# A change to a kernel

A Trainium2 kernel in raw Bass. Each change is traced through the code before it is run; then its result is given, and at the end why.

## The inputs

The reference program's inputs, by name, type and shape:

~~~text
x: float32 [3125, 256]
src: int32 [53125]
dst: int32 [53125]
L0_gnn_W1: float32 [256, 1024]
L0_gnn_b1: float32 [1024]
L0_gnn_g1: float32 [1024]
L0_gnn_beta1: float32 [1024]
L0_gnn_W2: float32 [1024, 512]
L0_gnn_b2: float32 [512]
L0_gnn_g2: float32 [512]
L0_gnn_beta2: float32 [512]
L0_gnn_W3: float32 [512, 256]
L0_gnn_b3: float32 [256]
L0_gnn_g3: float32 [256]
L0_gnn_beta3: float32 [256]
L0_mix_w_qkv: float32 [768, 256, 5]
L0_mix_bn_gamma: float32 [768]
L0_mix_bn_beta: float32 [768]
L0_mix_w_dw: float32 [768, 1, 5]
L0_mix_w_pw: float32 [768, 32, 1]
L0_mix_w_res: float32 [256, 512, 1]
L0_mix_b_res: float32 [256]
L0_ffn_attention_mask: float32 [8, 1, 1, 128]
L0_ffn_wr: float32 [256, 1]
L0_ffn_br: float32 [1]
L0_ffn_w1: float32 [256, 1024]
L0_ffn_b1: float32 [1024]
L0_ffn_w2: float32 [1024, 256]
L0_ffn_b2: float32 [256]
~~~

## The kernel

This version passes the check below. Parts that the changes do not touch are left out, as marked.

~~~python
from contextlib import ExitStack
import numpy as np
import concourse.bass as bass
from concourse import mybir
F32 = mybir.dt.float32
F16 = mybir.dt.float16
BF16 = mybir.dt.bfloat16
I32 = mybir.dt.int32
ALU = mybir.AluOpType
ACT = mybir.ActivationFunctionType
AX = mybir.AxisListType.X
N = 3125
E = 53125
P = 125
T = N // P
G = 5
D = 256
D1, D2, D3 = 1024, 512, 256
CW = G * P + 1
CH = CW // 2
NC = T // G
EC = 512
ER = -(-E // EC)
EQ = 4
HALO = 40
EW = EC + 2 * HALO
NWIN = -(-E // HALO)
EB = 32
# ... lines 29 to 33 left out
SHIFTS = 10
ROUNDS_EQ = HALO // SHIFTS
EQW = EC + HALO
KSEL = N // 2 - 1
EPS = 1e-5
F16_TOP = 32000.0
X_SCALE = 2048.0
BALL = float(np.float32(1.0 - 1e-5))
RMAX = float(np.arctanh(np.float64(np.float32(1.0 - 1e-5))))
ROUND = 1.5 * 2 ** 23
NT = 6
# ... lines 45 to 48 left out
RING = 4
XHAT = 256.0
HEAD = 5
LOOPS = (T - HEAD) // RING
FANNED = P // 16 * 16
# ... lines 54 to 65 stand in the diff
AFTER = {name: n + 1 for names in (ACT_MILESTONES, DVE_MILESTONES) for n, name in enumerate(names)}
class Steps:
    def __init__(self, eng, sem):
        self.eng, self.sem, self.base, self.k = eng, sem, 0, 0
    def did(self, ins):
        ins.then_inc(self.sem, 1)
        self.k += 1
    def settle(self):
        self.eng.wait_ge(self.sem, self.base + self.k)
    def enter(self, i, per):
        self.outer, self.per = self.k, per
        self.base, self.k = i * per + self.outer, 0
    def leave(self, times):
        assert self.k == self.per, (self.k, self.per)
        self.base, self.k = 0, self.outer + times * self.per
def free(ap, offset, dims):
    return bass.AP(ap.tensor, ap.offset + offset, [list(ap.ap[0])] + [list(d) for d in dims])
# ... lines 83 to 85 left out
def _build(ctx, nc, a, out, scratch):
    counts_dram, w_dram = scratch["counts"], scratch["w"]
    def sb(name, shape, dt):
        return ctx.enter_context(nc.sbuf_tensor(name, shape, dt))
    sems = {}
    def sem(name):
        if name not in sems:
            sems[name] = ctx.enter_context(nc.semaphore(name))
        return sems[name]
    def milestone(name):
        return sem("act_milestones" if name in ACT_MILESTONES else "dve_milestones")
    psum = ctx.enter_context(nc.psum_tensor("psum", [128, 8, 512], F32))
    rows = sb("rows", [128, T * D], F32)
    acc = sb("acc", [128, T * D], F32)
    big = sb("big", [128, 12800], F32)
# ... lines 101 to 104 left out
    scr = sb("scr", [128, 15328], F32)
    ident = sb("ident", [128, 128], F32)
    ones = sb("ones", [128, 128], F32)
    ident16 = sb("ident16", [128, 128], F16)
# ... lines 109 to 111 left out
    def take(region, n):
        t = {"scr": scr, "col": col, "wm": wm, "big": big}[region]
        o = at[region]
        at[region] = o + n
        assert at[region] <= t.shape[1], (region, at[region])
        return t[:, o:o + n]
    x_rows = rows[:P, :].rearrange("p (t d) -> p t d", t=T)
    x2 = rows[:P, :].bitcast(F16).rearrange("p (t h d) -> p t h d", t=T, h=2)
    accv = acc[:P, :].rearrange("p (t d) -> p t d", t=T)
    zv = accv
# ... lines 122 to 141 left out
    wq = take("wm", 2 * 768).rearrange("p (k n) -> p k n", k=2)
    wp = take("wm", NT * 128).rearrange("p (m n) -> p m n", m=NT)
    wres = take("wm", 4 * D).rearrange("p (k n) -> p k n", k=4)
    b1r, b2r, b3r = wm[:P, 0:1024], wm[:P, 1024:1536], wm[:P, 1536:1792]
    g3r, be3r = wm[:P, 1792:2048], wm[:P, 2048:2304]
    fb2r, wrr = wm[:P, 2304:2560], wm[:P, 2560:2816]
# ... lines 148 to 150 left out
    xbuf = take("scr", G * D)[:P].rearrange("p (t d) -> p t d", t=G)
    gram = take("scr", 512).rearrange("p (k n) -> p k n", k=2)
# ... lines 153 to 155 left out
    gw = scr[:, 0:2 * 768].rearrange("p (k n) -> p k n", k=2)
# ... lines 157 to 161 left out
    esrc = take("scr", EW)[:ER]
    ekey = take("scr", EW)[:ER]
    edp = take("scr", EW)[:ER]
    edt = take("scr", EW)[:ER]
    wkey = take("scr", EW)[:ER]
    fwd = take("scr", EC)[:ER]
# ... lines 168 to 188 stand in the diff
    nT16[1] = take("scr", 2 * CW)
    nT16 = [x.bitcast(F16).rearrange("p (n c) -> p n c", n=4) for x in nT16]
    be2w = take("scr", 512)[:P]
    at["scr"] = 0
    pre = [take("scr", 1024)[:P] for _ in range(2)]
    xT = take("scr", 8 * P).rearrange("p (k q) -> p k q", k=8)
# ... lines 195 to 212 left out
    stats = c_(T * 6)[:P].rearrange("p (t s) -> p t s", t=T)
    mv = c_(T * 2)[:P].rearrange("p (t s) -> p t s", t=T)
    rstd, dinv, ca, cb, cc, cd = (c_(T)[:P] for _ in range(6))
    dx, d2in, d2out, d3in, d3out = (c_(T)[:P] for _ in range(5))
    st2 = c_(12)[:P].rearrange("p (a s) -> p a s", a=2)
    st3, st4, mv3, mv4 = c_(6)[:P], c_(6)[:P], c_(2)[:P], c_(2)[:P]
    rs3, rs4, root3, root4 = (c_(1)[:P] for _ in range(4))
    mv2, rs2, root2 = c_(2)[:P], c_(1)[:P], c_(1)[:P]
# ... lines 221 to 228 stand in the diff
    ss1 = c_(4)
    bound = c_(8)
    w1_scale, w1_back, gw2_scale, gw2_back = (c_(1) for _ in range(4))
    y_scale, y_back, h2_scale = (c_(T)[:P] for _ in range(3))
# ... lines 233 to 238 left out
    flagf, flagi = c_(1), c_(1).bitcast(I32)
    wv, brc = (c_(T)[:P] for _ in range(2))
# ... lines 241 to 243 left out
    group_of, least_tile = c_(1)[:ER], c_(1)[:ER]
    tiles25 = c_(T)
# ... lines 246 to 252 stand in the diff
        return psum[:p, b, o:o + n]
    def turned(b, n):
        return psum[:, b, :].bitcast(F16)[:, 0:n * (P + 1)].rearrange("p (n q) -> p n q", n=n)[:, :, 0:P]
    def pair(i, p=128):
        return psum[:p, 2 * i:2 * i + 2, 0:CH]
# ... lines 258 to 269 left out
    def _(sp):
        def load(dst, src, name):
            sp.dma_start(dst, src).then_inc(sem(name), 16)
# ... lines 273 to 289 left out
        sp.wait_ge(sem("blocks_cleared"), 1)
        for b in range(4):
            load(wp[32 * b:32 * b + 32, :, 32 * b:32 * b + 32], a["wpw"][b], "mixw_loaded")
        for dst, name in ((g1c, "g1"), (be1c, "be1"), (fb1c, "fb1"), (g2c, "g2"), (be2c, "be2")):
# ... lines 294 to 296 left out
        sp.wait_ge(milestone("flag_ready"), AFTER["flag_ready"])
        far = sp.value_load(flagi[0:1, 0:1], min_val=0, max_val=1)
        with sp.If(far > 0):
            with sp.Fori(1, NWIN) as w:
                for side in (0, 1):
                    sp.wait_ge(sem("window_used"), w * 2 + (side - 1))
                    for dst, name in ((esrc_i, "src_pad"), (edst_i, "dst_pad")):
                        o = PADE - HALO + (w * HALO if side == 0 else w * (-HALO))
                        sp.dma_start(dst, bass.AP(a[name].tensor, o, [[EC, ER], [1, EW]])).then_inc(
# ... lines 306 to 313 stand in the diff
            sp.wait_ge(sem("landed"), groups)
        def fetch(t, s):
            load_rows(ring[s], counts_dram[t].rearrange("p (t q) -> p t q", t=T), f"ring_loaded{s}")
        def fetch_x(t, s):
            sp.dma_start(xslot[s], xd[:, bass.ds(t, 1), :].rearrange("p o d -> p (o d)")).then_inc(
                sem(f"xslot{s}_loaded"), 16)
        for layer in range(3):
            base = layer * T
            for t in range(HEAD):
                if base + t >= RING:
                    sp.wait_ge(sem("agg_done"), base + t - RING + 1)
                if layer == 0:
# ... lines 326 to 337 stand in the diff
                    sp.wait_ge(sem("fx_done"), 1)
                    fetch_x(t, 0)
            if layer == 1:
                sp.wait_ge(sem("h2_done"), T)
                load(f1, a["f1"].rearrange("(k p) n -> p k n", p=128), "ffnw_loaded")
                load(f2, a["f2"].rearrange("(k p) n -> p k n", p=128), "ffnw_loaded")
            with sp.Fori(0, LOOPS) as i:
                for k in range(HEAD, HEAD + RING):
                    sp.wait_ge(sem("agg_done"), i * RING + (base + k - RING + 1))
# ... lines 347 to 349 left out
                    if layer == 0:
                        sp.wait_ge(sem("fx_done"), i * RING + (k - RING + 1))
                        fetch_x(i * RING + k, k % RING)
        sp.wait_ge(milestone("router_done"), AFTER["router_done"])
        sp.wait_ge(sem("agg_done"), 3 * T)
        sp.dma_start(w_dram.rearrange("(p t) -> p t", t=T), wv).then_inc(sem("w_stored"), 16)
        sp.wait_ge(sem("w_stored"), 16)
        load_rows(wall, bass.AP(w_dram.tensor, 0, [[0, P], [1, N]]), "wall_loaded")
        od = out.rearrange("(t p) d -> p t d", p=P)
        with sp.Fori(0, NC) as i:
            sp.wait_ge(sem("final_done"), i * G + G)
            for lo, hi in PARTS_OF_ROWS:
                sp.dma_start(od[lo:hi, bass.ds(i * G, G), :], accv[lo:hi, bass.ds(i * G, G), :]).then_inc(
                    sem("stored"), 16)
        sp.wait_ge(sem("stored"), ROWS_IN * NC)
    @block.gpsimd
    def _(pool):
        done = Steps(pool, sem("pool_steps"))
        pool.memset(wb[:P, 0:3072], 0.0).then_inc(sem("zi_ready"), 1)
        pool.memset(eps, EPS).then_inc(sem("eps_ready"), 1)
        done.did(pool.memset(pool_pause, 0.0))
        pool.memset(eps_x, EPS / XHAT ** 2).then_inc(sem("eps_ready"), 1)
        pool.memset(wp[:, :, :], 0.0).then_inc(sem("blocks_cleared"), 1)
        done.did(pool.memset(ident[:, :], 0.0))
        done.did(pool.memset(ones[:, :], 1.0))
        done.did(pool.memset(kones[:, :], 0.0))
        done.settle()
        pool.affine_select(out=ident[:, :], in_=ident[:, :], compare_op=ALU.not_equal, fill=1.0, base=0,
                           pattern=[[-1, 128]], channel_multiplier=1).then_inc(sem("ident_ready"), 1)
        pool.wait_ge(sem("ident_ready"), 1)
# ... lines 380 to 386 stand in the diff
        pool.iota(group_of, pattern=[[0, 1]], base=0, channel_multiplier=1,
                  allow_small_or_imprecise_dtypes=True).then_inc(sem("iota_ready"), 1)
        pool.wait_ge(sem("ident_ready"), 2)
        pool.memset(free(zT, P * G, [[NC * CW, 2], [CW, NC], [1, 1]]), 0.0).then_inc(sem("ident_ready"), 1)
        pool.wait_ge(sem("ident_ready"), 3)
        pool.wait_ge(sem("zi_ready"), 1)
        pool.tensor_copy(zi[:, (T - 1) * P:T * P], ident[:P, 0:P]).then_inc(sem("zi_ready"), 1)
        pool.wait_ge(sem("counts_cleared"), ROWS_IN * T)
        pool.wait_ge(milestone("edges_ready"), AFTER["edges_ready"])
        pool.wait_ge(milestone("value_kept"), AFTER["value_kept"])
# ... lines 397 to 412 left out
        pool.wait_ge(sem("k_done"), 4 * NC)
        pool.memset(tri[:, :], 0.0).then_inc(sem("tri"), 1)
        pool.wait_ge(sem("tri"), 1)
        pool.affine_select(out=tri[:, :], in_=tri[:, :], compare_op=ALU.is_ge, fill=1.0, base=0,
                           pattern=[[-1, 128]], channel_multiplier=1).then_inc(sem("tri"), 1)
        pool.wait_ge(sem("rows1_ready"), T)
        pool.memset(free(nT16[1], P * G, [[CW, 4], [1, 1]]), 0.0).then_inc(sem("npad_done"), 1)
# ... lines 420 to 426 stand in the diff
        pool.wait_ge(milestone("fscale_done"), AFTER["fscale_done"])
        pieces = [(wa[:, c * 512:(c + 1) * 512], f1s[:, c], 0) for c in range(4)]
        pieces += [(wb[:, c * 512:(c + 1) * 512], f2s[:, c], 1) for c in range(4)]
        for c, (raw, kept, which) in enumerate(pieces):
# ... lines 431 to 435 left out
            pool.tensor_tensor(kept[:, 1, :], temp, kept[:, 0, :], ALU.subtract).then_inc(sem("fpiece_done"), 1)
            pool.wait_ge(sem("fpiece_done"), c + 1)
        def stage_rows(c):
# ... lines 439 to 445 left out
            pool.tensor_tensor(stage16[c % 2][:, 1], stage, stage16[c % 2][:, 0], ALU.subtract).then_inc(
# ... lines 447 to 466 left out
        done.did(dve.scalar_tensor_tensor(out=key, in0=esrc, scalar=float(N), in1=edp,
                                          op0=ALU.mult, op1=ALU.add))
        done.settle()
        done.did(dve.scalar_tensor_tensor(out=key, in0=est, scalar=float(P * (N - 1)), in1=key,
                                          op0=ALU.mult, op1=ALU.add))
        done.did(dve.scalar_tensor_tensor(out=edp, in0=edt, scalar=-float(P), in1=edp, op0=ALU.mult, op1=ALU.add))
# ... lines 473 to 483 left out
    def _(dve):
        done = Steps(dve, sem("dve_steps"))
        def layernorm_stats(src, width, n, t):
# ... lines 487 to 491 left out
            dve.bn_aggr(mv2, st2[:, 0:parts, :]).then_inc(sem(f"var{n}_done"), 1)
# ... lines 493 to 504 left out
        done.did(dve.scalar_tensor_tensor(out=bwd, in0=mid, scalar=float(N), in1=bwd, op0=ALU.is_lt, op1=ALU.mult))
        done.settle()
        done.did(dve.tensor_tensor(fwd, fwd, bwd, ALU.max))
        done.settle()
        dve.tensor_reduce(flagf[:ER], fwd, AX, ALU.max).then_inc(milestone("flag_part"), 1)
        dve.wait_ge(sem("flag_sum"), 1)
# ... lines 511 to 516 stand in the diff
                dve.wait_ge(sem("alike_used"), r - 1)
            dve.tensor_tensor(alike[r % 2], free(ekey, 0, [[0, SHIFTS], [1, EQW]]),
# ... lines 519 to 531 stand in the diff
                for side in (0, 1):
                    fs = sem("far_steps")
                    per = KEY_STEPS + 3 * (EC // EB)
                    inner = Steps(dve, fs)
                    inner.base = w * (2 * per) + (side - 2) * per
# ... lines 537 to 547 left out
        done.did(dve.scalar_tensor_tensor(out=bwd, in0=bwd, scalar=2.0e7, in1=free(ekey, HALO, [[1, EC]]),
                                          op0=ALU.mult, op1=ALU.add))
        done.settle()
        dve.tensor_scalar(bwd, bwd, 2.0e7, None, ALU.min).then_inc(milestone("index_ready"), 1)
        dve.scalar_tensor_tensor(out=fwd, in0=fwd, scalar=1.0, in1=self_, op0=ALU.add, op1=ALU.add).then_inc(
# ... lines 553 to 556 left out
        dve.tensor_copy(eidx[:, :].rearrange("p (r g) -> p r g", g=EQ), at_r).then_inc(milestone("edges_ready"), 1)
# ... lines 558 to 560 left out
        done.did(dve.tensor_scalar(group_of, group_of, ROUND, ROUND, ALU.add, ALU.subtract))
        done.settle()
        done.did(dve.tensor_scalar(group_of, group_of, 1.0, None, ALU.add))
        done.settle()
        dve.tensor_scalar(reach, tiles25[:ER], least_tile, group_of, ALU.is_ge, ALU.mult).then_inc(
# ... lines 566 to 655 stand in the diff
        last.then_inc(milestone("wp_done"), 1)
        dve.wait_ge(sem("bnsum_done"), 1)
        dve.tensor_scalar(tmp6, bank(3, 128, NT), 1.0 / N, None, ALU.mult).then_inc(milestone("bnvar_done"), 1)
        done.did(dve.tensor_scalar(bnt, bank(3, 128, NT, 16), 1.0 / N, None, ALU.mult))
        done.settle()
        dve.wait_ge(milestone("bnroot_done"), AFTER["bnroot_done"])
        done.did(dve.reciprocal(tmp6, tmp6))
        done.settle()
        done.did(dve.tensor_tensor(bns, tmp6, bng, ALU.mult))
        done.settle()
# ... lines 666 to 672 stand in the diff
        for L, width in ((0, D1), (1, D2)):
            o = 3 * L
# ... lines 675 to 689 left out
        for back, scale, src in ((w1_back, w1_scale, w1_back), (gw2_back, gw2_scale, bound[:, 1:2])):
# ... lines 691 to 719 left out
        for c in range(NC):
            hT = hTs[c % 2]
            for m in range(NT):
                dve.wait_ge(sem("s_done"), c * NT + (m + 1))
# ... lines 724 to 746 left out
                dve.tensor_tensor(q, q, tdiv, ALU.mult).then_inc(sem("o_done"), 1)
                dve.wait_ge(sem("o_done"), c * 4 + (n + 1))
# ... lines 749 to 755 stand in the diff
            done.settle()
            for j in range(G):
                t = c * G + j
                dve.tensor_tensor(x2[:, t, 1, :], xbuf[:, j, :], x2[:, t, 0, :], ALU.subtract).then_inc(
# ... lines 760 to 773 left out
        done.did(dve.tensor_scalar(f4, f4, BALL, None, ALU.min))
# ... lines 775 to 781 stand in the diff
            dve.tensor_scalar(hbuf[:, 0:width], bank(7, P, width), scale[:, bass.ds(t, 1)], None,
                              ALU.mult).then_inc(sem(f"hbuf{layer}_done"), 1)
            dve.wait_ge(sem(f"hi{layer}_done"), t + 1)
            dve.tensor_tensor(tile[:, t, 1, :], hbuf[:, 0:width], tile[:, t, 0, :], ALU.subtract).then_inc(
                sem(f"lo{layer}_done"), 1)
        def sum_rows(t, b):
# ... lines 788 to 791 left out
            dve.tensor_tensor(y16[:, 1, :], ysum, y16[:, 0, :], ALU.subtract).then_inc(sem("ylo_done"), 1)
# ... lines 793 to 796 left out
        def rows2_sum(t):
            dve.wait_ge(sem("h2_done"), t + 1)
            dve.wait_ge(sem("lo2_done"), t)
            dve.tensor_tensor(hbuf, bank(7, P, D2), be2w, ALU.add).then_inc(sem("hbuf2_done"), 1)
# ... lines 801 to 843 left out
        def step2(t, b, first=False, last=False):
# ... lines 845 to 875 left out
        def step3(t, b, first=False):
# ... lines 877 to 907 left out
        done.did(dve.reciprocal(g_scale, g_back))
        done.did(dve.tensor_tensor(out_back, g_back, f_back[:, 1:2], ALU.mult))
        dve.reciprocal(f_scale, f_back).then_inc(milestone("fscale_done"), 1)
        STEP3 = 10
        dve.wait_ge(sem("be3_added"), T)
        dve.wait_ge(sem("lo3_done"), T)
        for t in range(HEAD):
            step3(t, t % 2, first=t == 0)
        with dve.Fori(0, LOOPS) as i:
# ... lines 917 to 922 left out
        dve.tensor_scalar(wv, wv, brc[:, 0:1], None, ALU.add).then_inc(milestone("router_done"), 1)
        dve.wait_ge(milestone("router_done"), AFTER["router_done"])
        dve.tensor_scalar(pref, wv, -1.0, None, ALU.mult).then_inc(milestone("negw_done"), 1)
        def count_above(t):
            dve.wait_ge(sem("wall_loaded"), ROWS_IN)
# ... lines 928 to 930 left out
        def take_y(t):
            dve.wait_ge(sem("ypart_done"), t // G * 8 + 8)
            dve.scalar_tensor_tensor(out=x_rows[:, t, :], in0=accumulator(t % G), scalar=out_back[:P],
                                     in1=fb2r, op0=ALU.mult, op1=ALU.add).then_inc(sem("yffn_evac"), 1)
# ... lines 935 to 1002 left out
        dve.wait_ge(sem("xn2_added"), NC)
# ... lines 1004 to 1011 left out
    def _(act):
# ... lines 1013 to 1020 stand in the diff
        act.wait_ge(milestone("ratio2_done"), AFTER["ratio2_done"])
        act.activation(cb, cb, ACT.Sqrt, scale=float(D)).then_inc(milestone("norm_done"), 1)
# ... lines 1023 to 1039 stand in the diff
        for c in range(4):
            done.settle()
            done.did(act.activation(junk, wa[:, c * 512:(c + 1) * 512], ACT.Square, accum_out=ss1[:, c:c + 1]))
        for L, (w, nk, width, g, be) in enumerate(((w2, 8, D2, g1c, be1c), (w3, 4, D3, g2c, be2c))):
            o = 8 * L
            for k in range(nk):
# ... lines 1046 to 1049 left out
                done.did(act.activation(junk[:, 0:width], w[:, k, :], ACT.Square, scale=g[:, k:k + 1],
                                        accum_out=ssg[:, o + k:o + k + 1]))
# ... lines 1052 to 1057 stand in the diff
        done.did(act.activation(w1_back, bank(6, 128, 1, 22), ACT.Sqrt))
        act.activation(bound[:, 0:6], bank(6, 128, 6, 16), ACT.Sqrt).then_inc(milestone("bounds_read"), 1)
        act.wait_ge(milestone("bn_done"), AFTER["bn_done"])
        act.preload_act_table(ACT.Sqrt)
        def square(src, c, k):
            if c * 12 + k >= 3:
                act.wait_ge(sem("nc_done"), c * 12 + k - 2)
            dst = sq[:, k % 3, :]
            act.activation(halves(dst) if k >= NT else dst, src, ACT.Square).then_inc(sem("sq_done"), 1)
        def hidden(c, m):
            hT = hTs[c % 2]
            act.wait_ge(sem("qkv_done"), c * NT + (m + 1))
            if m == 0 and c >= 2:
                act.wait_ge(sem("res_done"), (c - 1) * G)
            act.activation(halves(hT[:, m, :]), pair(m % 2), ACT.Relu, scale=bns[:, m:m + 1],
                           bias=bnt[:, m:m + 1]).then_inc(sem("h_done"), 1)
            act.wait_ge(sem("h_done"), c * NT + (m + 1))
# ... lines 1075 to 1108 left out
        def turn_in(t, k_tiles, g, be, layer):
            act.wait_ge(sem(f"trx{layer}_done"), t + 1)
            act.wait_ge(sem(f"h{layer}_done"), t)
            for k in range(k_tiles):
                last = act.activation(xT[:, k, :], bank(5 + k // 4, 128, P, (k % 4) * P), ACT.Identity,
                                      scale=g[:, k:k + 1], bias=be[:, k:k + 1])
# ... lines 1115 to 1152 left out
        def step1(t, b, before=2):
# ... lines 1154 to 1180 left out
        def step2(t, b, first=False, last=False):
# ... lines 1182 to 1194 left out
        step2(T, 1, last=True)
        def turned_rows(c, n):
            tiles = ROUNDS[n]
            act.wait_ge(sem("tr_done"), c * 3 + n + 1)
            dst = free(nT16[c % 2], tiles[0] * P, [[P, len(tiles)], [CW, 4], [1, P]])
# ... lines 1200 to 1234 left out
        for c in range(NC):
            for m in range(8):
# ... lines 1237 to 1240 left out
                act.activation(halves(gtemp[q % GR]), inner(m), ACT.Gelu_apprx_tanh, scale=hid_back,
                               bias=fb1c[:, m:m + 1]).then_inc(sem("gelu_done"), 1)
# ... lines 1243 to 1246 left out
                if m % 4 and c >= 1 and passes < 2 * ACT_COUNTS:
                    t = T - ACT_COUNTS + passes // 2
                    act.wait_ge(sem("wall_loaded"), ROWS_IN)
# ... lines 1250 to 1259 left out
    def _(pe):
        def mm(o, l, r, start, stop):
            return pe.matmul(o, l, r, start=start, stop=stop)
        pe.wait_ge(sem("ident_ready"), 3)
# ... lines 1264 to 1293 stand in the diff
                for j in range(4):
                    last = pe.transpose(bank(4 + k, 128, P, j * P), zv[:, G * c + j, k * 128:(k + 1) * 128],
                                        ident[:P, 0:P])
                last.then_inc(sem("trz_done"), 1)
            pe.wait_ge(sem("z_done"), G * c + 5)
            pe.wait_ge(sem("zT_done"), 3 * c)
# ... lines 1300 to 1336 stand in the diff
            for k in range(2):
                last = mm(bank(3, 128, 1, 16 + m), wq[:, k, m * 128:(m + 1) * 128], zcol[:, k:k + 1],
# ... lines 1339 to 1378 left out
            last.then_inc(sem("qkv_done"), 1)
# ... lines 1380 to 1398 left out
                last.then_inc(sem("s_done"), 1)
# ... lines 1400 to 1460 left out
        def loads(layer, k, i):
            first = ROWS_IN * ((layer * T + k) // RING + 1)
# ... lines 1463 to 1512 left out
        def step1(t, k, i, before=2):
# ... lines 1514 to 1529 left out
        def step2(t, k, i, first=False):
# ... lines 1531 to 1660 left out
~~~

## The check

Each version is built for the chip and then run in the instruction-level simulator with its race detector on. The run must end, and the outputs must be finite and agree with the reference within bounds. A version can fail by a data race, a semaphore race, a deadlock, NaN or inf, wrong values, a read of memory that it has not written, or a refusal by the build. The simulator fills memory that was never written with NaN and refuses most reads of bytes that still belong to an earlier tile. The race detector takes semaphore waits and drains, with what follows from them, as order. Queue order serves between TensorE's matmuls and transposes, except in the row-tile case below; on another engine it does not order a compute instruction's write after an earlier compute instruction's read, whatever the distance. It also counts as data races, when nothing orders them, two engines on one PSUM bank and 32-partition quadrant, reads included; two matmuls from different row tiles of one tiling mode into one bank and quadrant; and two Pool instructions in which different Q7 cores both read or both write the same 16 partitions, the cores being counted from each operand's start partition. A wait on an engine's compute instruction covers its earlier compute instructions. Most reads of SBUF or PSUM bytes last written under another tensor's name are refused, padding included.

## Change 1, to the kernel above

~~~diff
--- before.py
+++ after.py
@@ -54,12 +54,13 @@
 PARTS_OF_ROWS = ((0, FANNED), (FANNED, P))
 ROWS_IN = 16 * len(PARTS_OF_ROWS)
 ACT_MILESTONES = (
-    "ident16_ready", "value_kept", "xroot_done", "norm_done", "log_done", "zrow_done", "droot_done", "bnroot_done",
+    "ident16_ready", "xroot_done", "norm_done", "log_done", "value_kept", "zrow_done", "droot_done", "bnroot_done",
     "bounds_read", "n4root_done", "tanh_done", "fnorm_done",
 )
 DVE_MILESTONES = (
-    "flag_part", "flag_ready", "index_ready", "value_ready", "edges_ready", "reach_ready", "needed_ready",
-    "xvar_done", "ratio2_done", "ratio_done", "needs_ready", "degree_read", "dinv_read", "nzrow_done", "gram_copied", "wp_done", "bnvar_done", "bn_done", "be2w_read",
+    "flag_part", "flag_ready", "xvar_done", "ratio2_done", "ratio_done", "zscale_ready",
+    "index_ready", "value_ready", "edges_ready", "reach_ready", "needed_ready", "needs_ready",
+    "nzrow_done", "gram_copied", "dinv_read", "wp_done", "bnvar_done", "bn_done", "be2w_read",
     "n4_ready", "f4_ready", "fscale_done", "router_done", "negw_done", "least_done", "last_done",
     "bound_found",
 )
@@ -168,21 +169,22 @@
     bwd = take("scr", EC)[:ER]
     edp16 = take("scr", EC // 2)[:ER].bitcast(BF16)
     edt16 = take("scr", EC // 2)[:ER].bitcast(BF16)
-    iop = take("scr", P * EB // 2)[:ER].bitcast(BF16).rearrange("p (q j) -> p q j", q=P)
+    iop = take("scr", P)[:ER].bitcast(BF16)
     hTs = [hT0, scr[:, at_edges:at_edges + NT * CW].rearrange("p (m c) -> p m c", m=NT)]
     late = take("big", EQ * ER // 2)
     evalue = late.bitcast(F16)
     eidx = sb("eidx", [128, EQ * ER], I32)
-    equal = acc[:ER, :].bitcast(BF16)
-    alike = [acc[:ER, s * SHIFTS * EQW // 2:(s + 1) * SHIFTS * EQW // 2].bitcast(F16).rearrange(
+    pairs_at = 2 * NC * CW
+    equal = big[:ER, pairs_at:pairs_at + EB * HALO].bitcast(BF16)
+    alike = [big[:ER, pairs_at + s * SHIFTS * EQW // 2:pairs_at + (s + 1) * SHIFTS * EQW // 2].bitcast(F16).rearrange(
         "p (s i) -> p s i", s=SHIFTS) for s in range(2)]
     OW = EB * (P + T)
     onehot = []
     for s in range(2):
-        o = 2 * NC * CW + s * OW // 2
+        o = pairs_at + s * OW // 2
         oh = big[:ER, o:o + OW // 2].bitcast(BF16)
-        onehot.append((oh[:, 0:EB * P].rearrange("p (q j) -> p q j", q=P),
-                       oh[:, EB * P:OW].rearrange("p (t j) -> p t j", t=T)))
+        onehot.append((oh[:, 0:EB * P].rearrange("p (j q e) -> p j q e", j=EB // 2, e=2),
+                       oh[:, EB * P:OW].rearrange("p (j t e) -> p j t e", j=EB // 2, e=2)))
     at["scr"] = at_edges
     ring = take("scr", RING * 1563)[:P].bitcast(F16)
     ring = [ring[:, s * 3126:s * 3126 + N].rearrange("p (t q) -> p t q", t=T) for s in range(RING)]
@@ -221,8 +223,8 @@
     eps = c_(1)
     bng, bnb, bns, bnt, wdw, tmp6 = (c_(NT) for _ in range(6))
     zcol = c_(2)
-    zrow = big[0:1, 11100:11100 + 256]
-    nzrow = big[0:1, 11100 + 256:11100 + 512]
+    zrow = big[0:1, 11900:11900 + 256]
+    nzrow = big[0:1, 11900 + 256:11900 + 512]
     g1c, be1c, fb1c, g2c, be2c = c_(8), c_(8), c_(8), c_(4), c_(4)
     ssw, ssg = c_(12), c_(12)
     ssb = c_(12)
@@ -246,7 +248,7 @@
     needed = c_(1)[:T]
     needs = c_(T).bitcast(I32)
     reach = d2in[:ER]
-    degree_rows = scr[:T, NT * CW + 2 * CW:NT * CW + 2 * CW + P]
+    xpoly, z_scale, z_shift = wv, y_scale, y_back
     wpieces = [(wa[:, c * 512:(c + 1) * 512], w1s[:, c]) for c in range(4)]
     wpieces += [(wb[:, c * 512:(c + 1) * 512], w2s[:, c]) for c in range(8)]
     def bank(b, p, n, o=0):
@@ -306,8 +308,8 @@
                             sem("window_loaded"), 16)
         sp.wait_ge(sem("counts_cleared"), ROWS_IN * T)
         load(w2, a["w2"].rearrange("(k p) n -> p k n", p=128), "layerw_loaded")
+        sp.wait_ge(milestone("needs_ready"), AFTER["needs_ready"])
         sp.wait_ge(sem("res_done"), T - G)
-        sp.wait_ge(milestone("needs_ready"), AFTER["needs_ready"])
         xd = a["x"].rearrange("(t p) d -> p t d", p=P)
         def landed(t):
             groups = sp.value_load(needs[0:1, bass.ds(t, 1)], min_val=1, max_val=GROUPS)
@@ -326,12 +328,16 @@
                     landed(t)
                 fetch(t, (base + t) % RING)
                 if layer == 0 and t == RING - 1:
+                    sp.wait_ge(sem("qkv_done"), NC * NT)
+                    sp.wait_ge(sem("s_done"), NC * NT)
+                    for dst, name, n in ((b1r, "b1", D1), (b2r, "b2", D2), (b3r, "b3", D3), (g3r, "g3", D3),
+                                         (be3r, "be3", D3)):
+                        load(dst, bass.AP(a[name].tensor, 0, [[0, P], [1, n]]), "rowa_loaded")
                     sp.wait_ge(sem("ft_done"), T)
                     sp.wait_ge(sem("res_done"), T)
                     for s in range(RING):
                         fetch_x(s, s)
-                    for dst, name, n in ((b1r, "b1", D1), (b2r, "b2", D2), (b3r, "b3", D3), (g3r, "g3", D3),
-                                         (be3r, "be3", D3), (fb2r, "fb2", D), (wrr, "wr", D)):
+                    for dst, name, n in ((fb2r, "fb2", D), (wrr, "wr", D)):
                         load(dst, bass.AP(a[name].tensor, 0, [[0, P], [1, n]]), "rowb_loaded")
                     load(brc[:, 0:1], bass.AP(a["br"].tensor, 0, [[0, P], [1, 1]]), "rowb_loaded")
                 if layer == 0 and t == RING:
@@ -380,7 +386,7 @@
         for b in range(4):
             done.did(pool.memset(kones[32 * b:32 * b + 32, 32 * b:32 * b + 32], 1.0))
             done.settle()
-        pool.iota(iop, pattern=[[1, P], [0, EB]], base=0, channel_multiplier=0,
+        pool.iota(iop, pattern=[[1, P], [0, 2]], base=0, channel_multiplier=0,
                   allow_small_or_imprecise_dtypes=True).then_inc(sem("ident_ready"), 1)
         pool.iota(tiles25, pattern=[[1, T]], base=0, channel_multiplier=0,
                   allow_small_or_imprecise_dtypes=True).then_inc(sem("iota_ready"), 1)
@@ -420,7 +426,7 @@
         pool.wait_ge(sem("lo2_done"), T)
         pool.wait_ge(sem("agg_done"), 2 * T)
         pool.memset(free(nT16[0], P * G, [[CW, 4], [1, 1]]), 0.0).then_inc(sem("npad_done"), 1)
-        pool.wait_ge(sem("rowb_loaded"), 16 * 8)
+        pool.wait_ge(sem("rowa_loaded"), 16 * 5)
         pool.wait_ge(sem("fx_done"), T)
         for t in range(T):
             pool.tensor_tensor(accv[:, t, :], accv[:, t, :], be3r, ALU.add).then_inc(sem("be3_added"), 1)
@@ -511,6 +517,60 @@
         done.did(dve.tensor_scalar(flagf[0:1], bank(7, 1, 1), 1.0, None, ALU.min))
         done.settle()
         dve.tensor_copy(flagi[0:1, 0:1], flagf[0:1]).then_inc(milestone("flag_ready"), 1)
+        dve.wait_ge(milestone("flag_ready"), AFTER["flag_ready"])
+        far = dve.value_load(flagi[0:1, 0:1], min_val=0, max_val=1)
+        dve.wait_ge(sem("x_loaded"), ROWS_IN)
+        for t in range(T):
+            done.did(dve.bn_stats(stats[:, t, :], x_rows[:, t, :]))
+        done.settle()
+        for t in range(T):
+            done.did(dve.bn_aggr(mv[:, t, :], stats[:, t:t + 1, :]))
+        done.settle()
+        means = mv[:, :, 0:1].rearrange("p t o -> p (t o)")
+        var = mv[:, :, 1:2].rearrange("p t o -> p (t o)")
+        dve.tensor_scalar(ca, var, EPS, None, ALU.add).then_inc(milestone("xvar_done"), 1)
+        dve.wait_ge(milestone("xroot_done"), AFTER["xroot_done"])
+        done.did(dve.reciprocal(rstd, rstd))
+        dve.wait_ge(milestone("xvar_done"), AFTER["xvar_done"])
+        done.did(dve.reciprocal(cb, ca))
+        done.settle()
+        dve.tensor_tensor(cb, var, cb, ALU.mult).then_inc(milestone("ratio2_done"), 1)
+        dve.wait_ge(milestone("norm_done"), AFTER["norm_done"])
+        done.did(dve.tensor_scalar(ca, cb, BALL, None, ALU.min))
+        done.did(dve.tensor_scalar(cb, cb, 1e-15, None, ALU.max))
+        done.settle()
+        done.did(dve.tensor_scalar(cc, ca, 1.0, None, ALU.add))
+        done.did(dve.tensor_scalar(cd, ca, -1.0, 1.0, ALU.mult, ALU.add))
+        done.settle()
+        done.did(dve.reciprocal(cd, cd))
+        done.settle()
+        dve.tensor_tensor(cc, cc, cd, ALU.mult).then_inc(milestone("ratio_done"), 1)
+        done.did(dve.tensor_tensor(dx, ca, ca, ALU.mult))
+        done.settle()
+        done.did(dve.tensor_scalar(xpoly, dx, 1.0 / 9.0, 1.0 / 7.0, ALU.mult, ALU.add))
+        done.settle()
+        for c in (1.0 / 5.0, 1.0 / 3.0, 1.0):
+            done.did(dve.tensor_tensor(xpoly, xpoly, dx, ALU.mult))
+            done.settle()
+            done.did(dve.tensor_scalar(xpoly, xpoly, c, None, ALU.add))
+            done.settle()
+        dve.wait_ge(milestone("log_done"), AFTER["log_done"])
+        done.did(dve.tensor_scalar(cd, cd, 0.5, None, ALU.mult))
+        done.did(dve.reciprocal(cb, cb))
+        done.settle()
+        done.did(dve.tensor_tensor(cd, cd, cb, ALU.mult))
+        done.did(dve.tensor_scalar(cc, ca, 0.1, None, ALU.is_lt))
+        done.settle()
+        done.did(dve.tensor_tensor(xpoly, xpoly, cd, ALU.subtract))
+        done.settle()
+        done.did(dve.tensor_tensor(xpoly, xpoly, cc, ALU.mult))
+        done.settle()
+        done.did(dve.tensor_tensor(cd, xpoly, cd, ALU.add))
+        done.settle()
+        done.did(dve.tensor_tensor(z_scale, rstd, cd, ALU.mult))
+        done.settle()
+        dve.scalar_tensor_tensor(out=z_shift, in0=means, scalar=-1.0, in1=z_scale, op0=ALU.mult,
+                                 op1=ALU.mult).then_inc(milestone("zscale_ready"), 1)
         done.settle()
         for r in range(ROUNDS_EQ):
             if r >= 2:
@@ -519,13 +579,11 @@
                               free(ekey, 1 + r * SHIFTS, [[1, SHIFTS], [1, EQW]]), ALU.is_equal).then_inc(
                 sem("alike_ready"), 1)
         dve.wait_ge(sem("alike_used"), ROUNDS_EQ)
-        done.did(dve.tensor_copy(bwd, bank(1, ER, EC)))
-        done.did(dve.tensor_copy(fwd, bank(0, ER, EC)))
+        done.did(dve.tensor_copy(bwd, bank(3, ER, EC)))
+        done.did(dve.tensor_copy(fwd, bank(2, ER, EC)))
         self_ = free(esrc, HALO, [[1, EC]])
         done.did(dve.tensor_tensor(self_, free(dstf, HALO, [[1, EC]]), self_, ALU.is_equal))
         done.settle()
-        dve.wait_ge(milestone("flag_ready"), AFTER["flag_ready"])
-        far = dve.value_load(flagi[0:1, 0:1], min_val=0, max_val=1)
         with dve.If(far > 0):
             dve.memset(sqjunk[:, 0:1], 0.0).then_inc(sem("window_used"), 1)
             with dve.Fori(1, NWIN) as w:
@@ -566,90 +624,34 @@
             milestone("reach_ready"), 1)
         done.did(dve.tensor_copy(edp16, free(edp, HALO, [[1, EC]])))
         done.did(dve.tensor_copy(edt16, free(edt, HALO, [[1, EC]])))
-        dve.wait_ge(sem("x_loaded"), ROWS_IN)
-        for t in range(T):
-            done.did(dve.bn_stats(stats[:, t, :], x_rows[:, t, :]))
-        done.settle()
         dve.wait_ge(sem("reach_turned"), 1)
-        dve.tensor_reduce(needed, bank(0, T, ER), AX, ALU.max).then_inc(milestone("needed_ready"), 1)
-        for t in range(T):
-            done.did(dve.bn_aggr(mv[:, t, :], stats[:, t:t + 1, :]))
-        done.settle()
-        var = mv[:, :, 1:2].rearrange("p t o -> p (t o)")
-        dve.tensor_scalar(ca, var, EPS, None, ALU.add).then_inc(milestone("xvar_done"), 1)
-        dve.wait_ge(milestone("xroot_done"), AFTER["xroot_done"])
-        done.did(dve.reciprocal(rstd, rstd))
-        dve.wait_ge(milestone("xvar_done"), AFTER["xvar_done"])
-        done.did(dve.reciprocal(cb, ca))
-        done.settle()
-        dve.tensor_tensor(cb, var, cb, ALU.mult).then_inc(milestone("ratio2_done"), 1)
-        for t in range(T):
-            done.did(dve.tensor_scalar(x_rows[:, t, :], x_rows[:, t, :], mv[:, t, 0:1], rstd[:, t:t + 1],
-                                       ALU.subtract, ALU.mult))
-        dve.wait_ge(milestone("norm_done"), AFTER["norm_done"])
-        done.did(dve.tensor_scalar(ca, cb, BALL, None, ALU.min))
-        done.did(dve.tensor_scalar(cb, cb, 1e-15, None, ALU.max))
-        done.settle()
-        done.did(dve.tensor_scalar(cc, ca, 1.0, None, ALU.add))
-        done.did(dve.tensor_scalar(cd, ca, -1.0, 1.0, ALU.mult, ALU.add))
-        done.settle()
-        done.did(dve.reciprocal(cd, cd))
-        done.settle()
-        dve.tensor_tensor(cc, cc, cd, ALU.mult).then_inc(milestone("ratio_done"), 1)
-        done.did(dve.tensor_tensor(dx, ca, ca, ALU.mult))
-        done.settle()
-        done.did(dve.tensor_scalar(rstd, dx, 1.0 / 9.0, 1.0 / 7.0, ALU.mult, ALU.add))
-        done.settle()
-        for c in (1.0 / 5.0, 1.0 / 3.0, 1.0):
-            done.did(dve.tensor_tensor(rstd, rstd, dx, ALU.mult))
-            done.settle()
-            done.did(dve.tensor_scalar(rstd, rstd, c, None, ALU.add))
-            done.settle()
-        dve.wait_ge(milestone("log_done"), AFTER["log_done"])
-        done.did(dve.tensor_scalar(cd, cd, 0.5, None, ALU.mult))
-        done.did(dve.reciprocal(cb, cb))
-        done.settle()
-        done.did(dve.tensor_tensor(cd, cd, cb, ALU.mult))
-        done.did(dve.tensor_scalar(cc, ca, 0.1, None, ALU.is_lt))
-        done.settle()
-        done.did(dve.tensor_tensor(rstd, rstd, cd, ALU.subtract))
-        done.settle()
-        done.did(dve.tensor_tensor(rstd, rstd, cc, ALU.mult))
-        done.settle()
-        done.did(dve.tensor_tensor(cd, rstd, cd, ALU.add))
-        done.settle()
-        for t in range(T):
-            dve.tensor_scalar(zv[:, t, :], x_rows[:, t, :], cd[:, t:t + 1], None, ALU.mult).then_inc(
-                sem("z_done"), 1)
+        dve.tensor_reduce(needed, bank(2, T, ER), AX, ALU.max).then_inc(milestone("needed_ready"), 1)
         dve.wait_ge(sem("needed_turned"), 1)
-        dve.tensor_scalar(needs[0:1, :], bank(0, 1, T, 128), 1.0, None, ALU.max).then_inc(milestone("needs_ready"), 1)
+        dve.tensor_scalar(needs[0:1, :], bank(2, 1, T, 128), 1.0, None, ALU.max).then_inc(milestone("needs_ready"), 1)
         dve.wait_ge(sem("ident_ready"), 2)
         done.settle()
         for b in range(EC // EB):
             ohp, oht = onehot[b % 2]
             if b >= 2:
                 dve.wait_ge(sem("degree_used"), b - 1)
-            done.did(dve.tensor_tensor(ohp, free(edp16, b * EB, [[0, P], [1, EB]]), iop, ALU.is_equal))
-            dve.tensor_tensor(oht, free(edt16, b * EB, [[0, T], [1, EB]]), iop[:, 0:T, :],
-                              ALU.is_equal).then_inc(sem("onehot_done"), 1)
-        dve.wait_ge(sem("degree_used"), EC // EB)
-        dve.tensor_copy(degree_rows, bank(7, T, P)).then_inc(milestone("degree_read"), 1)
-        dve.wait_ge(sem("degree_turned"), 1)
-        dve.tensor_scalar(dinv, bank(7, P, T, 128), 1.0, None, ALU.add).then_inc(milestone("dinv_read"), 1)
-        dve.wait_ge(milestone("droot_done"), AFTER["droot_done"])
-        done.did(dve.reciprocal(dinv, dinv))
-        done.settle()
+            done.did(dve.tensor_tensor(ohp, free(edp16, b * EB, [[2, EB // 2], [0, P], [1, 2]]),
+                                       free(iop, 0, [[0, EB // 2], [2, P], [1, 2]]), ALU.is_equal))
+            dve.tensor_tensor(oht, free(edt16, b * EB, [[2, EB // 2], [0, T], [1, 2]]),
+                              free(iop, 0, [[0, EB // 2], [2, T], [1, 2]]), ALU.is_equal).then_inc(
+                sem("onehot_done"), 1)
         dve.wait_ge(milestone("zrow_done"), AFTER["zrow_done"])
         dve.tensor_scalar(nzrow, zrow, -1.0 / N, None, ALU.mult).then_inc(milestone("nzrow_done"), 1)
         dve.wait_ge(sem("gram_done"), 1)
-        done.did(dve.tensor_copy(zcol, bank(2, 128, 2)))
-        dve.tensor_copy(gram, psum[:, 0:2, 0:D]).then_inc(milestone("gram_copied"), 1)
+        done.did(dve.tensor_copy(zcol, bank(1, 128, 2, 416)))
+        dve.tensor_copy(gram, psum[:, 0, :].rearrange("p (k n) -> p k n", k=2)).then_inc(milestone("gram_copied"), 1)
+        dve.wait_ge(sem("degree_used"), EC // EB)
+        dve.tensor_scalar(dinv, bank(7, P, T), 1.0, None, ALU.add).then_inc(milestone("dinv_read"), 1)
         done.settle()
         dve.wait_ge(sem("mixw_loaded"), 16 * 10)
         dve.wait_ge(sem("gw_done"), 1)
         for k in range(2):
             done.did(dve.tensor_tensor(gw[:, k, 0:512], bank(4 + 2 * k, 128, 512), wq[:, k, 0:512], ALU.mult))
-            last = dve.tensor_tensor(gw[:, k, 512:768], bank(5 + 2 * k, 128, 256), wq[:, k, 512:768], ALU.mult)
+            last = dve.tensor_tensor(gw[:, k, 512:768], bank(5, 128, 256, 256 * k), wq[:, k, 512:768], ALU.mult)
             last.then_inc(sem("wgw_done"), 1)
         for m in range(NT):
             last = dve.tensor_scalar(wp[:, m, :], wp[:, m, :], wdw[:, m:m + 1], None, ALU.mult)
@@ -666,7 +668,10 @@
         done.did(dve.tensor_tensor(bnt, bnt, bns, ALU.mult))
         done.settle()
         dve.tensor_tensor(bnt, bnb, bnt, ALU.subtract).then_inc(milestone("bn_done"), 1)
-        done.did(dve.tensor_scalar(dx, dinv, X_SCALE, None, ALU.mult))
+        dve.wait_ge(milestone("droot_done"), AFTER["droot_done"])
+        done.did(dve.reciprocal(dinv, dinv))
+        done.settle()
+        done.did(dve.scalar_tensor_tensor(out=dx, in0=dinv, scalar=X_SCALE, in1=rstd, op0=ALU.mult, op1=ALU.mult))
         done.did(dve.tensor_scalar(ca, dinv, 1.0 / X_SCALE, None, ALU.mult))
         done.settle()
         dve.wait_ge(milestone("bounds_read"), AFTER["bounds_read"])
@@ -749,7 +754,8 @@
             dve.wait_ge(sem("rows1_ready"), c * G)
             for j in range(G):
                 t = c * G + j
-                done.did(dve.tensor_scalar(xbuf[:, j, :], x_rows[:, t, :], dx[:, t:t + 1], None, ALU.mult))
+                done.did(dve.tensor_scalar(xbuf[:, j, :], x_rows[:, t, :], mv[:, t, 0:1], dx[:, t:t + 1],
+                                           ALU.subtract, ALU.mult))
             done.settle()
             for j in range(G):
                 done.did(dve.tensor_copy(x2[:, c * G + j, 0, :], xbuf[:, j, :]))
@@ -775,7 +781,7 @@
         done.did(dve.reciprocal(n4, n4))
         done.settle()
         dve.tensor_tensor(f4, f4, n4, ALU.mult).then_inc(milestone("f4_ready"), 1)
-        dve.wait_ge(sem("rowb_loaded"), 16 * 8)
+        dve.wait_ge(sem("rowa_loaded"), 16 * 5)
         def rows_out(t, width, tile, scale, layer):
             dve.wait_ge(sem(f"h{layer}_done"), t + 1)
             dve.wait_ge(sem(f"lo{layer}_done"), t)
@@ -1013,8 +1019,6 @@
         done = Steps(act, sem("act_steps"))
         act.wait_ge(sem("ident_ready"), 1)
         act.copy(ident16[:, :], ident[:, :]).then_inc(milestone("ident16_ready"), 1)
-        act.wait_ge(sem("value_turned"), 1)
-        act.copy(evalue, bank(3, 128, EQ * ER)).then_inc(milestone("value_kept"), 1)
         act.wait_ge(sem("eps_ready"), 2)
         act.wait_ge(milestone("xvar_done"), AFTER["xvar_done"])
         act.activation(rstd, ca, ACT.Sqrt).then_inc(milestone("xroot_done"), 1)
@@ -1023,17 +1027,28 @@
         act.wait_ge(milestone("ratio_done"), AFTER["ratio_done"])
         act.activation(cd, cc, ACT.Ln).then_inc(milestone("log_done"), 1)
         act.wait_ge(sem("ident_ready"), 3)
-        for c in range(NC):
+        act.wait_ge(milestone("zscale_ready"), AFTER["zscale_ready"])
+        def z_rows(c):
+            for t in range(c * G, c * G + G):
+                act.activation(zv[:, t, :], x_rows[:, t, :], ACT.Identity, scale=z_scale[:, t:t + 1],
+                               bias=z_shift[:, t:t + 1]).then_inc(sem("z_done"), 1)
+        def turned_z(c):
             for k in range(2):
                 act.wait_ge(sem("trz_done"), 3 * c + k + 1)
                 act.copy(zT[:, k, c * CW:c * CW + 4 * P], bank(4 + k, 128, 4 * P)).then_inc(sem("zT_done"), 1)
             act.wait_ge(sem("trz_done"), 3 * c + 3)
             act.copy(zT[:, :, c * CW + 4 * P:c * CW + 5 * P],
                      bank(6, 128, 2 * P).rearrange("p (k q) -> p k q", k=2)).then_inc(sem("zT_done"), 1)
-        act.wait_ge(sem("zsum_done"), 1)
-        act.copy(zrow, bank(3, 1, D)).then_inc(milestone("zrow_done"), 1)
-        act.wait_ge(milestone("dinv_read"), AFTER["dinv_read"])
-        act.activation(dinv, dinv, ACT.Sqrt).then_inc(milestone("droot_done"), 1)
+        z_rows(0)
+        z_rows(1)
+        turned_z(0)
+        for c in range(2, NC):
+            z_rows(c)
+        turned_z(1)
+        act.wait_ge(sem("value_turned"), 1)
+        act.copy(evalue, bank(3, 128, EQ * ER)).then_inc(milestone("value_kept"), 1)
+        for c in range(2, NC):
+            turned_z(c)
         act.wait_ge(sem("layerw_loaded"), 48)
         act.wait_ge(sem("cols_loaded"), 80)
         junk = sqw
@@ -1052,6 +1067,10 @@
             done.settle()
             last = act.activation(ssb[:, o:o + nk], be, ACT.Square)
             last.then_inc(sem("squares_done"), 1)
+        act.wait_ge(sem("zsum_done"), 1)
+        act.copy(zrow, bank(1, 1, D)).then_inc(milestone("zrow_done"), 1)
+        act.wait_ge(milestone("dinv_read"), AFTER["dinv_read"])
+        act.activation(dinv, dinv, ACT.Sqrt).then_inc(milestone("droot_done"), 1)
         act.wait_ge(milestone("bnvar_done"), AFTER["bnvar_done"])
         act.activation(tmp6, tmp6, ACT.Sqrt, bias=eps).then_inc(milestone("bnroot_done"), 1)
         act.wait_ge(sem("bounds_done"), 1)
@@ -1264,30 +1283,33 @@
         pe.wait_ge(milestone("flag_part"), AFTER["flag_part"])
         mm(bank(7, 1, 1), ones[:ER, 0:1], flagf[:ER], True, True).then_inc(sem("flag_sum"), 1)
         pe.wait_ge(milestone("ident16_ready"), AFTER["ident16_ready"])
-        for r in range(ROUNDS_EQ):
+        def count_alike(r):
             pe.wait_ge(sem("alike_ready"), r + 1)
             for k in range(SHIFTS):
                 first, final = r + k == 0, r * SHIFTS + k == HALO - 1
                 behind = HALO - 1 - r * SHIFTS - k
-                mm(bank(0, ER, EC), ident16[:ER, 0:ER], alike[r % 2][:, k, HALO:HALO + EC], first, final)
-                last = mm(bank(1, ER, EC), ident16[:ER, 0:ER], alike[r % 2][:, k, behind:behind + EC], first, final)
+                mm(bank(2, ER, EC), ident16[:ER, 0:ER], alike[r % 2][:, k, HALO:HALO + EC], first, final)
+                last = mm(bank(3, ER, EC), ident16[:ER, 0:ER], alike[r % 2][:, k, behind:behind + EC], first, final)
             last.then_inc(sem("alike_used"), 1)
-        for name, b, tile in (("index", 2, bwd), ("value", 3, fwd)):
+        def turn_edges(name, b, tile):
             pe.wait_ge(milestone(f"{name}_ready"), AFTER[f"{name}_ready"])
             for g in range(EQ):
                 last = pe.transpose(bank(b, 128, ER, g * ER), tile[:, g * 128:(g + 1) * 128], ident[:ER, 0:ER])
             last.then_inc(sem(f"{name}_turned"), 1)
-        pe.wait_ge(milestone("reach_ready"), AFTER["reach_ready"])
-        pe.transpose(bank(0, T, ER), reach, ident[:ER, 0:ER]).then_inc(sem("reach_turned"), 1)
-        pe.wait_ge(milestone("needed_ready"), AFTER["needed_ready"])
-        pe.transpose(bank(0, 1, T, 128), needed, ident[:T, 0:T]).then_inc(sem("needed_turned"), 1)
+        def turn_reach():
+            pe.wait_ge(milestone("reach_ready"), AFTER["reach_ready"])
+            pe.transpose(bank(2, T, ER), reach, ident[:ER, 0:ER]).then_inc(sem("reach_turned"), 1)
+        def turn_needed():
+            pe.wait_ge(milestone("needed_ready"), AFTER["needed_ready"])
+            pe.transpose(bank(2, 1, T, 128), needed, ident[:T, 0:T]).then_inc(sem("needed_turned"), 1)
         def degree(b):
             ohp, oht = onehot[b % 2]
             pe.wait_ge(sem("onehot_done"), b + 1)
             for j in range(EB):
-                last = mm(bank(7, T, P), oht[:, :, j], ohp[:, :, j], b + j == 0, b == EC // EB - 1 and j == EB - 1)
+                last = mm(bank(7, P, T), ohp[:, j // 2, :, j % 2], oht[:, j // 2, :, j % 2], b + j == 0,
+                          b == EC // EB - 1 and j == EB - 1)
             last.then_inc(sem("degree_used"), 1)
-        for c in range(NC):
+        def turn_z(c):
             for k in range(2):
                 pe.wait_ge(sem("z_done"), G * c + 4)
                 pe.wait_ge(sem("zT_done"), 3 * c - 3 + k + 1 if c else 0)
@@ -1300,37 +1322,58 @@
             for k in range(2):
                 last = pe.transpose(bank(6, 128, P, k * P), zv[:, G * c + 4, k * 128:(k + 1) * 128], ident[:P, 0:P])
             last.then_inc(sem("trz_done"), 1)
-        pe.wait_ge(milestone("needs_ready"), AFTER["needs_ready"])
-        pe.wait_ge(milestone("value_kept"), AFTER["value_kept"])
-        left = list(range(EC // EB))
-        for t in range(T):
-            if t % 3 and left:
-                degree(left.pop(0))
-            for m in range(2):
-                mm(bank(m, 128, D), zv[:, t, m * 128:(m + 1) * 128], zv[:, t, :], t == 0, False)
-            last = mm(bank(3, 1, D), ones[:P, 0:1], zv[:, t, :], t == 0, t == T - 1)
-        assert not left
+        def gram_rows(lo, hi):
+            for t in range(lo, hi):
+                pe.wait_ge(sem("z_done"), t + 1)
+                for m in range(2):
+                    mm(bank(0, 128, D, m * D), zv[:, t, m * 128:(m + 1) * 128], zv[:, t, :], t + m == 0, False)
+                last = mm(bank(1, 1, D), ones[:P, 0:1], zv[:, t, :], t == 0, t == T - 1)
+            return last
+        turn_z(0)
+        gram_rows(0, 2)
+        count_alike(0)
+        count_alike(1)
+        gram_rows(2, 4)
+        count_alike(2)
+        gram_rows(4, 5)
+        count_alike(3)
+        turn_z(1)
+        gram_rows(5, 10)
+        turn_edges("index", 2, bwd)
+        turn_edges("value", 3, fwd)
+        turn_z(2)
+        gram_rows(10, 11)
+        turn_reach()
+        gram_rows(11, 12)
+        turn_needed()
+        for b in range(T - 12):
+            last = gram_rows(12 + b, 13 + b)
+            if b < T - 13:
+                degree(b)
+            if b == 3 or b == 7:
+                turn_z(3 if b == 3 else 4)
         last.then_inc(sem("zsum_done"), 1)
-        pe.wait_ge(milestone("degree_read"), AFTER["degree_read"])
-        pe.transpose(bank(7, P, T, 128), degree_rows, ident[:T, 0:T]).then_inc(sem("degree_turned"), 1)
+        degree(T - 13)
+        degree(T - 12)
         pe.wait_ge(milestone("nzrow_done"), AFTER["nzrow_done"])
         for m in range(2):
-            mm(bank(m, 128, D), nzrow[:, m * 128:(m + 1) * 128], zrow, False, True)
+            mm(bank(0, 128, D, m * D), nzrow[:, m * 128:(m + 1) * 128], zrow, False, m == 1)
         for k in range(2):
-            last = mm(bank(2, 128, 1, k), zrow[:, k * 128:(k + 1) * 128], ones[0:1, 0:1], True, True)
+            last = mm(bank(1, 128, 1, 416 + k), zrow[:, k * 128:(k + 1) * 128], ones[0:1, 0:1], True, True)
         last.then_inc(sem("gram_done"), 1)
+        for b in range(T - 11, EC // EB):
+            degree(b)
         pe.wait_ge(milestone("gram_copied"), AFTER["gram_copied"])
         pe.wait_ge(sem("mixw_loaded"), 16 * 10)
         pe.wait_ge(sem("zT_done"), 3 * NC)
-        pe.wait_ge(milestone("dinv_read"), AFTER["dinv_read"])
         for m in range(2):
-            for n0, n1, b in ((0, 512, 4 + 2 * m), (512, 768, 5 + 2 * m)):
+            for n0, n1, b, o in ((0, 512, 4 + 2 * m, 0), (512, 768, 5, m * 256)):
                 for k in range(2):
-                    last = mm(bank(b, 128, n1 - n0), gram[:, k, m * 128:(m + 1) * 128], wq[:, k, n0:n1],
+                    last = mm(bank(b, 128, n1 - n0, o), gram[:, k, m * 128:(m + 1) * 128], wq[:, k, n0:n1],
                               k == 0, k == 1)
         last.then_inc(sem("gw_done"), 1)
         pe.wait_ge(sem("wgw_done"), 2)
-        pe.wait_ge(milestone("zrow_done"), AFTER["zrow_done"])
+        pe.wait_ge(milestone("value_kept"), AFTER["value_kept"])
         for m in range(NT):
             for k in range(2):
                 mm(bank(3, 128, 1, m), gw[:, k, m * 128:(m + 1) * 128], ones[:, 0:1], k == 0, k == 1)
~~~

### Trace

1. The hunks in order:
   - Milestone tuples: `value_kept` goes after `log_done`; `degree_read` goes; `zscale_ready` is new.
   - `iop` shrinks to 125 words. `equal` and `alike` leave `acc` for `big` at `pairs_at`. The one-hot layout becomes (j, q, e).
   - `zrow`/`nzrow` move to `big` 11900. `degree_rows` goes. `xpoly, z_scale, z_shift` alias `wv, y_scale, y_back`.
   - SP: `needs_ready` wait moved; five row loads go early on `rowa_loaded`; three stay on `rowb_loaded`.
   - Pool: iota pattern; the be3 wait is on `rowa_loaded`.
   - DVE: LayerNorm block moved up; banks 0/1 become 2/3; gram in bank 0; degree read straight; `dx` carries `rstd`; wait on `rowa_loaded`.
   - ACT: z rows produced here; zrow and droot after the squares.
   - PE: reordered into functions, degree turned, `gw` banks packed.

2. Milestones. ACT order in code: ident16, xroot, norm, log, value_kept, (squares), zrow, droot, bnroot, bounds_read. It equals the tuple. DVE: flag_ready, xvar, ratio2, ratio, zscale, index, value, edges, reach, needed, needs, nzrow, gram_copied, dinv_read, wp_done. It also equals the tuple, so every `AFTER` value is right.

3. `big`. `pairs_at` = 2*5*626 = 6260. `alike`: 2*10*552/2 = 5520, ending at 11780. One-hots: 2*2400, ending at 11060. `zrow`/`nzrow` use 11900 to 12412. `zrow`/`nzrow` do not meet the other two. The start of `late` rests on an omitted `at["big"]`. `equal` takes 1280 words over `alike[0]`, and the far branch is behind `dve.wait_ge(sem("alike_used"), ROUNDS_EQ)`.

4. z arithmetic. `z_scale = rstd*cd` and `z_shift = -mean*z_scale`, so ACT gives (x-mean)*rstd*cd, as before. `rstd` is no longer scratch, since the polynomial uses `xpoly`. Later `dx = dinv*X_SCALE*rstd`, applied to `x - mean`, repeats the old product. ACT reads `x_rows` after `zscale_ready`, which follows DVE's `x_loaded` wait.

5. One-hots. `iop[2q+e] = q`: pattern [[1,125],[0,2]] gives 250 elements. The input `[[2,16],[0,125],[1,2]]` matches output (16,125,2). Three free dimensions suit `s3s3d3_tt`, which the Trainium skill describes as three 3-D patterns. PE uses `ohp[:, j // 2, :, j % 2]`, [104,125], as stationary and [104,25] as moving, giving bank 7 [125,25], the shape `dinv` reads.

6. Could PE, ACT and DVE block each other? PE: turn_z(0) needs z_done 5; ACT makes 10 before turned_z(0). count_alike(0..3) need DVE, which needs only `alike_used`. turn_z(1) needs z_done 10 and zT_done 3. turn_edges("value") then releases ACT. turn_z(2) needs zT_done 4, 5, 6, and turned_z(1) stands before ACT's `value_turned` wait. Inside the 13-trip loop, degrees 0 to 11 run; 12 and 13 follow. DVE's one-hot b=15 needs `degree_used` 14, which they give. Then zrow, nzrow, gram_done, degrees 14 and 15. `degree_used` reaches 16 without `gram_copied`. No cycle in the printed lines.

7. PSUM. Bank 0: the start flag is only at t+m = 0, clearing the whole bank; m=1 at t=0 finds clear bits and overwrites, as the Trainium skill's PSUM page says for columns sharing one bank. Bank 1 is rewritten at 416 only after `nzrow_done`, hence after ACT's copy. Bank 2 is reused for reach after `reach_ready`, later on DVE than its bank-2 copies. Bank 3 is rewritten after `value_kept`. Bank 5 takes two finished groups at 0 and 256, and DVE reads `256 * k`. Closed.

8. Squares now run before `dinv_read`, beside one-hot work, writing `junk = sqw`. The address of `sqw` is omitted; nothing is concluded.

9. Early row loads. b1r to be3r cover `wm` 0 to 2304, exactly `wq` (1536) and `wp` (768). The new waits `qkv_done` 30 and `s_done` 30 come first. fb2r and wrr, 2304 to 2816, lie over `wres` and keep the `res_done` T wait. The overwrites are guarded so far as printed.

10. Who waits for the remaining three loads? Before: both printed waits were `rowb_loaded` at 16*8 = 128, covering b1, b2, b3, g3, be3, fb2, wr and br. After: Pool waits `rowa_loaded` 80 and DVE waits `rowa_loaded` 80, which cover the five early rows. `rowb_loaded` receives only 3*16 = 48, and no printed line waits for it.

11. The readers of those bytes stay. `dve.tensor_scalar(wv, wv, brc[:, 0:1], None, ALU.add)` reads brc, and `take_y` reads `in1=fb2r`. Could another wait cover them? DVE has `ring_loaded`, `be3_added`, `lo3_done` and `wall_loaded` type chains. All rest on rowa or on other DMAs. SP issues the rowb loads before later fetches, but the Trainium skill's DMA page says completion is not FIFO per issuing engine: a later k = 1 DMA's full semaphore says nothing of an earlier k = 16 DMA's other 15 engines. SP itself never waits on `rowb_loaded` in print.

12. Could an omitted unchanged line hold the wait? If it kept the old full count of 128, 48 would never reach it and the engine would hang. A wait of 48 or less would not have singled out these three among eight loads in the old code. The printed lines show no wait for `rowb_loaded` ahead of the DVE reads of `brc` and `fb2r`.

13. Weighing: milestones, banks, z formula and the handshake close. The fault is the split semaphore, whose second half lost its waiters. It is present on every schedule, as the detector looks for order and not timing. The forecast is a data race between the rowb loads and the DVE readers of layer 3 or the router; a hidden wait at 128 would make it a hang instead.

Verdict before the run: it fails with a data race (chance of passing: 17 in 100).

### Result

The version failed with a semaphore race.

~~~text
SemaphoreRace: The program ends on core 0 but no engine of the core is ordered after these semaphore increments. Wait for each on core 0 before the program ends (a plain Pool drain also waits for Pool's own DMAs):
  semaphore $125 rowb_loaded: SP (I-233) (incremented it to 16), SP (I-234) (incremented it to 32), SP (I-235) (incremented it to 48)
~~~

## Trying a fix

Step 10 found this fault: the message's increments of `rowb_loaded` to 16, 32 and 48 (SP I-233 to I-235) are its three remaining loads. A wait for 48 on Pool, before the `be3_added` increments, orders Pool and, through them, DVE's printed readers.

~~~diff
--- before.py
+++ after.py
@@ -428,4 +428,5 @@
         pool.memset(free(nT16[0], P * G, [[CW, 4], [1, 1]]), 0.0).then_inc(sem("npad_done"), 1)
         pool.wait_ge(sem("rowa_loaded"), 16 * 5)
+        pool.wait_ge(sem("rowb_loaded"), 16 * 3)
         pool.wait_ge(sem("fx_done"), T)
         for t in range(T):
~~~

Pool now waits for the full 48, and DVE's `be3_added` wait for T passes that order on before `step3`, `brc` and `take_y`. No cycle is added: Pool already waits for `agg_done` at 2 * T, which needs fetches that SP issues after these loads. What remains is a left-out line that reads `wrr` or `fb2r` before `be3_added`, or a second fault, such as one in the left-out use of `sqw`. Chance of passing: 83 in 100.

The patched version passed the check.

The pass confirms that a full-count wait on Pool is enough for the check; the patched version was not run on a chip. The patch cures the fault: Pool is now ordered after the three increments, and DVE's printed readers follow `be3_added`. Pool's `be3r` additions read none of the three late loads yet now wait for them. A wait on DVE itself, ahead of its readers, is another place. That no left-out line reads them earlier is not shown by the printed lines.

## Why change 1 failed

The rule is the message's own: some engine must be ordered after each of these DMA increments before the program ends. The old waits for `16 * 8` on Pool and DVE met it and also ordered the later readers.

On a chip the unread semaphore alone shows no harm. The Trainium skill's DMA page says that only the full increment means landed data and that completion is not FIFO per issuing engine. The reads come two layers later, so stale bytes are unlikely; not run.

The trace in hindsight. Step 10 found the cause. An error is in step 13, which turned it into "a data race between the rowb loads and the DVE readers". It assumed without checking that the bytes were unordered. The check lists a semaphore race as a failure separate from a data race. Three increments with no printed waiter point to it from the printed diff alone, before any reader is considered. The message's end-of-program rule is a property of the semaphore, whatever reads `fb2r` or `brc`. Why no data race was reported first is not shown by any run.

Step 7 is also thin. It passes over `turn_edges("index", 2, bwd)`, which reuses bank 2 before the reach transpose. That reuse closes: `index_ready` comes after DVE's bank 2 and bank 3 copies. The index transposes are likely read before `edges_ready`, which DVE passes before `reach_ready`.

To carry over. When a change splits one DMA semaphore into two, list for each half its increments and a wait for its full count. A half with increments that no engine is ordered after before the program ends is a semaphore race, whatever reads its bytes.
